# A change to a kernel

A Trainium2 kernel in raw Bass for eight cores. Each change is traced through the code before it is run; then its result is given, and at the end why.

## The inputs

From the reference program:

~~~python
kernel_name = 'mk_adj_preln_d4_adj_r2_6d0a5b'
~~~

The reference program's inputs, by name, type and shape, before any split over the cores:

~~~text
x: float32 [16, 512, 128]
adj: float32 [512, 512]
L0_gnn_W1: float32 [256, 128]
L0_gnn_b1: float32 [256]
L0_gnn_g1: float32 [256]
L0_gnn_be1: float32 [256]
L0_gnn_W2: float32 [128, 256]
L0_gnn_b2: float32 [128]
L0_gnn_g2: float32 [128]
L0_gnn_be2: float32 [128]
L1_gnn_Wg0: float32 [128, 128]
L1_gnn_bg0: float32 [128]
L1_gnn_Wg1: float32 [128, 128]
L1_gnn_bg1: float32 [128]
L1_gnn_Wih: float32 [4, 512, 128]
L1_gnn_Whh: float32 [4, 512, 128]
L1_gnn_bih: float32 [4, 512]
L1_gnn_bhh: float32 [4, 512]
L2_gnn_w1_loop: float32 [128, 128]
L2_gnn_w1_neigh: float32 [128, 128]
L2_gnn_b1: float32 [128]
L2_gnn_w2_loop: float32 [128, 128]
L2_gnn_w2_neigh: float32 [128, 128]
L2_gnn_b2: float32 [128]
L3_gnn_Wc: float32 [128, 128]
L3_gnn_bc: float32 [128]
L3_gnn_g1: float32 [128]
L3_gnn_be1: float32 [128]
L3_gnn_Wq: float32 [128, 128]
L3_gnn_Wk: float32 [128, 128]
L3_gnn_Wv: float32 [128, 128]
L3_gnn_Wo: float32 [128, 128]
L3_gnn_bo: float32 [128]
L3_gnn_g2: float32 [128]
L3_gnn_be2: float32 [128]
L3_gnn_W1: float32 [128, 256]
L3_gnn_b1: float32 [256]
L3_gnn_W2: float32 [256, 128]
L3_gnn_b2: float32 [128]
L3_gnn_g3: float32 [128]
L3_gnn_be3: float32 [128]
~~~

## The kernel

This version passes the check below. Parts that the changes do not touch are left out, as marked.

~~~python
import concourse.bass as bass
from concourse import mybir
from contextlib import ExitStack
P = 128
F32 = mybir.dt.float32
F32R = mybir.dt.float32r
ALU = mybir.AluOpType
ACT = mybir.ActivationFunctionType
X_AXIS = mybir.AxisListType.X
CORES = 8
GRAPHS, NODES, D = 16, 512, 128
OWN = GRAPHS // CORES
NT = NODES // P
HID = 256
HEADS, HD = 4, 32
EPS = 1e-5
SCALE = 1.0 / (HD ** 0.5)
SQUARINGS = 11
# ... lines 19 to 27 left out
for _name, _n in (("ident", 1), ("L0_W1", 2), ("L0_W2", 2),
# ... lines 29 to 34 left out
PAIRS = GRAPHS // 2
LN_TILES = [2 * NT] * PAIRS + [NT] * (4 * OWN) + [1] * (NT * OWN) + [NT] * OWN
LN_AT = [sum(LN_TILES[:j]) for j in range(len(LN_TILES))]
LN_L1, LN_L2, LN_L3 = PAIRS, PAIRS + OWN, PAIRS + 2 * OWN
LN_X1, LN_X2, LN_OUT = PAIRS + 3 * OWN, PAIRS + 4 * OWN, PAIRS + (4 + NT) * OWN
SECOND = list(range(OWN, GRAPHS)) + list(range(OWN))
S_SLOT, RMAX_SLOT, PA_SLOT = 2, 6, 10
CELLS = [(p, s) for p in range(1, 5) for s in range(p)]
GATES = [(0, 2, 3) if s == 0 else (0, 2, 1, 3) for _, s in CELLS]
LOADS = [(0, (gate,)) for gate in GATES[0]]
for _n in range(1, len(CELLS)):
    LOADS += [(_n, (0, 2)), (_n, (3,) if CELLS[_n][1] == 0 else (1, 3))]
# ... lines 47 to 57 stand in the diff
STACK = len(PRODUCTS) * HD
UNSTACKED = 4
PT_TURNS = 4
KEPT_BY_DVE = [q for q in range(TURNS) if q % 2 == 1]
def build(nc, d, out):
    with ExitStack() as ctx:
        v, a, g, t = nc.vector, nc.scalar, nc.gpsimd, nc.tensor
        def sb(name, shape, dt=F32, where=ctx):
            return where.enter_context(nc.sbuf_tensor(name, shape, dt))
        def sem(name):
            return ctx.enter_context(nc.semaphore(name))
        PS = ctx.enter_context(nc.psum_tensor("PS", [P, 8, NODES], F32))
        def bank(i):
            return PS[:, i, :]
        def bank_tiles(i):
            return PS[:, i, :].rearrange("p (t d) -> p t d", t=NT)
        W = sb("W", [P, NBLOCKS, P])
# ... lines 75 to 77 left out
        ones = sb("ones", [P, P])
        MHALF = sb("MHALF", [P, 2 * NT])
        X = sb("X", [P, OWN, NT, D])
        adjT = sb("adjT", [P, NT, NODES])
# ... lines 82 to 110 left out
        hn = sb("hn", [P, 2, NT, D])
# ... lines 112 to 114 left out
        rowsum, colsum, deg, dinv, rabs, any_, applied, eig_vec, trace_parts = (tiny[:, NT * i:NT * i + NT] for i in range(9))
        rmax, shift, rshift, trace, inv_trace, norm_scale, lam = (tiny[:, 9 * NT + i:9 * NT + i + 1] for i in range(7))
        den, num = (tiny[:, 9 * NT + 7 + i:9 * NT + 8 + i] for i in range(2))
        row_sums = tiny[:, 9 * NT + 9:9 * NT + 9 + NT]
# ... lines 119 to 134 left out
        with ExitStack() as late:
# ... lines 136 to 142 left out
            GA = sb("GA", [P, OWN, 4, NODES], where=late)
# ... lines 144 to 149 left out
        vec_row = GA[:, 1, 3, :]
# ... lines 151 to 153 left out
        SUM = sb("SUM", [P, TILES, HEADS])
# ... lines 155 to 180 left out
        ident = W[:, 0, :]
# ... lines 182 to 189 left out
        def row4(name):
            return row(name).unsqueeze(1).to_broadcast([P, NT, D])
        def tiles(ap):
# ... lines 193 to 199 left out
        ln_stats, ln_moments, ln_var, ln_rstd, ln_scale, ln_bias = (sem(f"ln_{n}") for n in ("stats", "moments", "var", "rstd", "scale", "bias"))
# ... lines 201 to 205 left out
        e_done, e_act, e_dve, e_trace, e_sum, e_total, e_scale, e_start, e_vec, e_row, e_den = (
            sem(f"eig_{n}") for n in ("done", "act", "dve", "trace", "sum", "total", "scale", "start", "vec", "row", "den"))
        stacked = [[sem(f"stacked{k}_{pair}") for pair in range(HEADS // 2)] for k in range(OWN)]
        nd_ok, nd_ps, two_ok, lamI_ok = (sem(n) for n in ("nd_ok", "nd_ps", "two_ok", "lamI_ok"))
# ... lines 210 to 221 left out
        f_hT, f_hF, f_half, f_c1, f_h1, f_z, f_zh, f_zl, f_c2, f_o = (
            sem(f"f_{n}") for n in ("hT", "hF", "half", "c1", "h1", "z", "zh", "zl", "c2", "o"))
# ... lines 224 to 236 left out
        def dve_moments(dve, j, src):
# ... lines 238 to 247 left out
            v.tensor_scalar(NMEAN[:, at], MV[:, at, 0], -1.0, None, ALU.mult).then_inc(ln_var, 1)
# ... lines 249 to 251 left out
        def pool_scales(pool, j):
            pool.wait_ge(ln_rstd, j + 1)
            if j < PAIRS:
                both = ln_of(RSTD, j).rearrange("p (b t) -> p b t", b=2)
                g.tensor_tensor(both, both, dinv.unsqueeze(1).to_broadcast([P, 2, NT]), ALU.mult).then_inc(ln_scale, 1)
                pool.wait_ge(ln_scale, j + 1)
            g.tensor_tensor(ln_of(NBIAS, j), ln_of(NMEAN, j), ln_of(RSTD, j), ALU.mult).then_inc(ln_bias, 1)
# ... lines 259 to 261 left out
        def act_norm_relu(act, j, first, b, dst):
            act.wait_ge(ln_bias, j + 1)
            for i in range(NT):
                last = a.activation(dst[:, i, :], x_rows(b)[:, i, :], ACT.Relu, bias=ln_of(NBIAS, j, first + i), scale=ln_of(RSTD, j, first + i))
                if j >= PAIRS and i % 2 == 1:
                    last.then_inc(own_norm, 1)
            return last
# ... lines 269 to 282 left out
        def transposes(ps, blocks):
            for i, x in enumerate(blocks):
                last = t.transpose(ps[:, i, :], x, ident)
            return last
        EIG = (6, 7)
        def eig_src(s):
            return PA if s % 2 == 0 else PB
        def eig_dst(s):
            return PB if s % 2 == 0 else PA
# ... lines 292 to 295 left out
        def act_kept(n):
            return sum(x in BLOCKS_BY_ACT for x in range(n))
        def wait_kept(eng, n):
            if act_kept(n):
                eng.wait_ge(e_act, act_kept(n))
            if n - act_kept(n):
                eng.wait_ge(e_dve, n - act_kept(n))
        def pe_half(pe, n, half):
            s, r = n // NT, n % NT
            if half == 0:
# ... lines 306 to 309 left out
                elif r >= 2:
                    if n - 2 in BLOCKS_BY_ACT:
                        pe.wait_ge(e_act, act_kept(n - 1))
                    else:
                        pe.wait_ge(e_dve, n - 1 - act_kept(n - 1))
                elif s in NORMED:
                    pe.wait_ge(e_total, NORMED.index(s) + 1)
            for m in (2 * half, 2 * half + 1):
                last = t.matmul(bank(EIG[n % 2]), eig_src(s)[:, m, r * P:(r + 1) * P], eig_src(s)[:, m, :], start=m == 0, stop=m == NT - 1)
            if half == 1:
                last.then_inc(e_done, 1)
        def pe_block(pe, n):
            pe_half(pe, n, 0)
            pe_half(pe, n, 1)
        def pe_blocks(pe, blocks):
            for n in range(*blocks):
                pe_block(pe, n)
        def pe_norm(pe, s):
            pe.wait_ge(e_trace, NORMED.index(s) + 1)
            wait_kept(pe, NT * s)
            t.matmul(bank(EIG[1])[:, 0:NT], ones[:], trace_parts, start=True, stop=True).then_inc(e_sum, 1)
        def act_block(act, n):
            s, r = n // NT, n % NT
            if s in NORMED:
# ... lines 334 to 340 stand in the diff
            for n in range(*blocks):
                if n in BLOCKS_BY_ACT:
                    act_block(act, n)
        def dve_trace(dve, s):
            wait_kept(dve, NT * s)
            for m in range(NT):
                last = v.scalar_tensor_tensor(trace_rows[:, m, :], eig_src(s)[:, m, m * P:(m + 1) * P].bitcast(F32), 1.0, ident,
                                              ALU.mult, ALU.mult, accum_out=trace_parts[:, m:m + 1])
            last.then_inc(e_trace, 1)
        def dve_scale(dve, s):
            i = NORMED.index(s)
            dve.wait_ge(e_sum, i + 1)
            v.reduce_sum(trace, bank(EIG[1])[:, 0:NT], X_AXIS).then_inc(e_total, 1)
# ... lines 354 to 356 left out
            v.scalar_tensor_tensor(norm_scale, inv_trace, 512.0, inv_trace, ALU.mult, ALU.mult).then_inc(e_scale, 1)
        def dve_block(dve, n):
            s, r = n // NT, n % NT
            if s in NORMED:
                dve.wait_ge(e_scale, 2 * NORMED.index(s) + 2)
            dve.wait_ge(e_done, n + 1)
            if s in NORMED:
                v.tensor_scalar(eig_dst(s)[:, r, :], bank(EIG[n % 2]), norm_scale, None, ALU.mult).then_inc(e_dve, 1)
            else:
                v.tensor_copy(eig_dst(s)[:, r, :], bank(EIG[n % 2])).then_inc(e_dve, 1)
        def dve_blocks(dve, blocks):
            for n in range(*blocks):
                if n not in BLOCKS_BY_ACT:
                    dve_block(dve, n)
# ... lines 371 to 376 left out
        with nc.Block() as block:
            @block.sync
            def _(sp):
                def x_load(j):
                    sp.dma_start(X[:] if j == 0 else XR[:, 2 * j - OWN:2 * j - OWN + 2], d["x"][:, 2 * j:2 * j + 2]).then_inc(x_in[j], 16)
                sp.dma_start(adjT[:], d["adjT"]).then_inc(adjT_in, 16)
# ... lines 383 to 393 left out
                sp.wait_ge(nd_ok, 1)
# ... lines 395 to 408 left out
            def _(act):
                def load_table(func):
                    a.activation(unused[:, tables[0]:tables[0] + 1], ones[:, 0:1], func)
                    tables[0] += 1
                tables = [0]
                def setup():
                    act.wait_ge(adjT_in, 16)
                    for m in range(NT):
                        a.activation(matH[:, m, :], adjT[:, m, :], ACT.Copy).then_inc(mat_hi, 1)
                def normalize(b):
# ... lines 419 to 421 left out
                    act_norm_relu(act, b // 2, NT * (b % 2), b, hn[:, b % 2]).then_inc(norm_ok, 1)
                def row_bounds(m):
                    act.wait_ge(s_ok, m + 1)
                    a.activation(PA[:, m, :], PB[:, m, :].bitcast(F32), ACT.Abs, accum_out=rabs[:, m:m + 1]).then_inc(rabs_ok, 1)
                def scaled(m):
                    act.wait_ge(rshift_ok, 1)
                    a.activation(PA[:, m, :], PB[:, m, :].bitcast(F32), ACT.Copy, scale=rshift).then_inc(pa_scaled, 1)
                def first_pass():
                    for b in range(4):
                        normalize(b)
                        if b == 1:
                            act.wait_ge(setup_sums, 3)
                            a.activation(rs_row[:], PS[0:RANK1, 6, :], ACT.Copy).then_inc(rs_ok, 1)
# ... lines 435 to 446 left out
                def second_pass():
                    act_blocks(act, E_BN1)
                    act.wait_ge(bn_affine, 1)
                    for i, b in enumerate(SECOND):
                        if i >= 2:
                            act.wait_ge(y_ok, i - 1)
                        for h in range(2):
                            last = a.activation(hr[:, i % 2, h, :], H1[:, h, b, :], ACT.Relu, bias=AFF[:, 2 + h:3 + h], scale=AFF[:, h:h + 1])
                        last.then_inc(hr_ok, 1)
                    act_block(act, E_BN2[0])
                    act.wait_ge(bn_affine, 2)
                    for k in range(OWN):
# ... lines 459 to 475 stand in the diff
                        a.activation(aggS[:, k, :], bank(3 * k), ACT.Copy).then_inc(g_kept1, 1)
                    for k in range(OWN):
                        act.wait_ge(g_w1, k + 1)
                        a.activation(HF[:, k, :], bank(3 * k + 1), ACT.Relu).then_inc(hf_ok, 1)
                def gates(k, n, js):
                    p, s = CELLS[n]
                    width = NODES // p
                    for j in js:
                        gate = GATES[n][j]
                        act.wait_ge(l_gate[k], sum(len(x) for x in GATES[:n]) + j + 1)
                        a.activation(GA[:, k, gate, 0:width], gate_bank(k, n, gate), ACT.Tanh if gate == 2 else ACT.Sigmoid,
# ... lines 487 to 501 left out
                def layer2():
                    for k in range(OWN):
                        act_block(act, E_LN2[0] + 2 * k)
                        act_norm_relu(act, LN_L2 + k, 0, k, hn[:, k])
                    for k in range(OWN):
                        act.wait_ge(f_hT, k + 1)
                        a.activation(hF[:, k, :], bank(3 * k), ACT.Copy).then_inc(f_hF, 1)
                    for k in range(OWN):
                        act.wait_ge(own_agg, OWN + k + 1)
                        a.activation(aggS[:, k, :], bank(3 * k + 1), ACT.Copy).then_inc(own_kept, 1)
                    act_block(act, E_LN2[0] + NT)
                    for k in range(OWN):
                        act.wait_ge(f_c1, k + 1)
                        a.activation(h1F[:, k, :], bank(3 * k + 2), ACT.Relu, bias=col("L2_b1")).then_inc(f_h1, 1)
                    act_block(act, E_LN2[0] + NT + 2)
# ... lines 517 to 535 stand in the diff
                        a.activation(hF[:, k, :], bank(4 * k), ACT.Copy, scale=two_over[:]).then_inc(p_xpF, 1)
                    x1_kept(0)
                    projections_kept(0)
                    load_table(ACT.Exp)
                    x1_kept(1)
                    exps(0)
                    projections_kept(1)
                    exps(1)
                def x1_kept(k):
                    act.wait_ge(p_t, k + 1)
                    a.activation(h1F[:, k, :], bank(4 * k + 2), ACT.Copy).then_inc(p_x1F, 1)
                def projections_kept(k):
                    for part in range(2):
                        act.wait_ge(p_proj, 2 * k + part + 1)
                        a.activation(qk[:, k, part, 0, :], bank(4 * k + (3, 0)[part]), ACT.Copy).then_inc(p_hi, 1)
                    act.wait_ge(p_v, k + 1)
                    a.activation(vT[:, k], bank_tiles(4 * k + 1), ACT.Copy).then_inc(p_vc, 1)
                def exps(q):
                    for h in range(2):
                        n = 2 * q + h
                        act.wait_ge(at_m, n + 1)
                        a.activation(SM[:, q % 3, h, :], SM[:, q % 3, h, :], ACT.Exp, bias=MN[:, q % 3, h:h + 1], scale=-1.0,
                                     accum_out=SUM[:, q // 2, n % HEADS:n % HEADS + 1]).then_inc(at_e, 1)
                def sums_kept(tile):
# ... lines 560 to 562 left out
                    a.activation(RF[:, tile % 2, :], bank(6 + tile % 2)[:, P:2 * P], ACT.Copy).then_inc(at_rf, 1)
                def attention():
                    for q in range(TURNS):
# ... lines 566 to 569 left out
                        for h in range(1 if q in KEPT_BY_DVE else 2):
                            act.wait_ge(at_t, 2 * q + h + 1)
                            a.activation(PT[:, q % PT_TURNS, h, :], bank(4 + h), ACT.Copy).then_inc(at_pa, 1)
                        if q + 2 < TURNS:
                            exps(q + 2)
                def feedforward():
                    for k in range(OWN):
                        act.wait_ge(m_t, k + 1)
                        a.activation(hF[:, k, :], bank(ff_bank(k, 0)), ACT.Copy).then_inc(m_xF, 1)
# ... lines 579 to 589 left out
                heads()
# ... lines 591 to 593 left out
            def _(pool):
                def low_part(b):
# ... lines 596 to 599 left out
                    g.tensor_tensor(hnL[:, b % 2], hn[:, b % 2], hnH[:, b % 2].bitcast(F32), ALU.subtract).then_inc(lo_ok, 1)
# ... lines 601 to 606 left out
                g.memset(ones[:], 1.0).then_inc(const_ok, 1)
                g.memset(MHALF[:], -0.5).then_inc(const_ok, 1)
                pool.wait_ge(const_ok, 2)
                for m in range(2, NT):
                    pool.wait_ge(mat_hi, m + 1)
                    g.tensor_tensor(matL[:, m, :], adjT[:, m, :], matH[:, m, :].bitcast(F32), ALU.subtract).then_inc(mat_lo_pool, 1)
# ... lines 613 to 622 left out
                for b in range(GRAPHS):
# ... lines 624 to 628 left out
                    if 0 <= m < NT:
                        pool.wait_ge(adj_in, 16)
                        g.tensor_tensor(PB[:, m, :], adjN[:, m, :], adjT[:, m, :], ALU.add).then_inc(s_ok, 1)
# ... lines 632 to 635 left out
                for j in range(LN_L1, LN_L2):
# ... lines 637 to 651 left out
                for i in range(TILES - 1):
# ... lines 653 to 655 left out
                    g.tensor_scalar(Z1[:, k, j, :], Z[:, k, j, :], ln_of(RSTD, LN_X2 + i), ln_of(NBIAS, LN_X2 + i), ALU.mult, ALU.add).then_inc(q_aff, 1)
                    pool.wait_ge(q_aff, i + 1)
                    g.tensor_tensor(Z1[:, k, j, :], Z1[:, k, j, :], row("L3_g2"), ALU.mult).then_inc(q_mul, 1)
# ... lines 659 to 668 left out
            def _(dve):
                count = [0]
                def step(ins):
                    count[0] += 1
                    ins.then_inc(dve_step, 1)
                    dve.wait_ge(dve_step, count[0])
# ... lines 675 to 677 left out
                def diagonal(src, lo):
                    for m in range(NT):
                        last = v.tensor_copy(matH[:, m, m * P:(m + 1) * P], src(m))
                    step(last)
# ... lines 682 to 685 left out
                def high_part(b):
# ... lines 687 to 689 left out
                    v.tensor_copy(hnH[:, b % 2], hn[:, b % 2]).then_inc(hi_ok, 1)
                def setup():
                    dve.wait_ge(adjT_in, 16)
                    step(v.reduce_sum(colsum, adjT[:], X_AXIS))
                    dve.wait_ge(vec_in, 16)
                    step(v.scalar_tensor_tensor(deg, colsum, 1.0, cols("adj_diag"), ALU.add, ALU.subtract))
                    x_moments(0)
                    dve.wait_ge(w_ident, 16)
                    for m in range(NT):
                        last = v.tensor_tensor(Dg[:, m, :], adjT[:, m, m * P:(m + 1) * P], ident, ALU.add)
                    last.then_inc(dg_ok, 1)
                    for m in range(2):
                        dve.wait_ge(mat_hi, m + 1)
                        last = v.tensor_tensor(matL[:, m, :], adjT[:, m, :], matH[:, m, :].bitcast(F32), ALU.subtract)
# ... lines 704 to 717 left out
                def bn_moments(js):
                    for j in js:
                        last = v.bn_aggr(bmv[:, j, :], bst[:, j, :, :])
                    step(last)
                    v.tensor_scalar(bve[:, js[0]:js[-1] + 1], bmv[:, js[0]:js[-1] + 1, 1], EPS, None, ALU.add).then_inc(bn_var, 1)
                def aggregated(b):
# ... lines 724 to 726 left out
                    v.tensor_tensor(aggS[:, b % 2, :], bank(b % 2), dinvB[:], ALU.mult).then_inc(agg_kept, 1)
                def eig_start(b):
# ... lines 729 to 734 left out
                    if b == RMAX_SLOT + 4:
                        dve.wait_ge(shift_ps, 1)
                        step(v.tensor_scalar(shift, bank(6)[:, P:P + 1], 1e-30, None, ALU.max))
                        v.reciprocal(rshift, shift).then_inc(rshift_ok, 1)
                    if b == PA_SLOT + NT:
                        dve.wait_ge(pa_scaled, NT)
                        for m in range(NT):
                            blk = slice(m * P, (m + 1) * P)
                            last = v.tensor_tensor(PA[:, m, blk], PA[:, m, blk].bitcast(F32), ident, ALU.add)
                        last.then_inc(pa_ok, 1)
                def first_pass():
# ... lines 746 to 763 left out
                    step(v.tensor_tensor(AFF[:, 0:2], bve[:, 0:2], cols("L0_g1"), ALU.mult))
                    step(v.tensor_tensor(AFF[:, 2:4], bmv[:, 0:2, 0], AFF[:, 0:2], ALU.mult))
                    v.tensor_tensor(AFF[:, 2:4], cols("L0_be1"), AFF[:, 2:4], ALU.subtract).then_inc(bn_affine, 1)
                    dve_blocks(dve, E_BN1)
                def mask(part):
                    if part == 0:
                        step(v.tensor_scalar(NB[:], adjN[:], 0.0, None, ALU.is_gt))
                    if part == 1:
                        step(v.reduce_max(any_, NB[:], X_AXIS))
                    if part == 2:
                        step(v.tensor_scalar(NB[:], NB[:], 1.0, 1e9, ALU.subtract, ALU.mult))
                    if part == 3:
                        for m in range(NT):
                            v.tensor_scalar(NB[:, m, :], NB[:, m, :], any_[:, m:m + 1], None, ALU.mult)
                        v.tensor_scalar(NS[:], any_, -SCALE, None, ALU.mult).then_inc(mask_ok, 1)
                def rank1_factors(part):
                    if part == 0:
                        dve.wait_ge(rs_ok, 1)
                        v.tensor_scalar(sign[:], ident[0:RANK1, 0:RANK1], -2.0, 1.0, ALU.mult, ALU.add)
                        v.tensor_copy(one_rows[:], ones[0:2, :])
                        v.tensor_copy(bias_high[:], ROW[0:RANK1, 0:len(RANK1_ROWS), :])
                        step(v.tensor_copy(rs_high[:], rs_row[:]))
                    if part == 1:
                        v.tensor_scalar(bias_signed[:], bias_high[:].bitcast(F32), sign[:, 1:2], None, ALU.mult)
                        step(v.tensor_scalar(rs_signed[:], rs_high[:].bitcast(F32), sign[:, 2:3], None, ALU.mult))
                    if part == 2:
                        v.scalar_tensor_tensor(flat(bias_rows[:]), flat(ROW[0:RANK1, 0:len(RANK1_ROWS), :]), ident[0:RANK1, 1:2], flat(bias_signed[:]),
                                               ALU.mult, ALU.add)
                        v.scalar_tensor_tensor(sum_rows[:], rs_row[:], ident[0:RANK1, 2:3], rs_signed[:], ALU.mult, ALU.add).then_inc(rank1_ok, 1)
                def second_pass():
                    dve.wait_ge(agg_ok, GRAPHS)
                    diagonal(lambda m: adjT[:, m, m * P:(m + 1) * P], adj_lo)
# ... lines 796 to 804 left out
                    step(v.tensor_tensor(bmean[:, 2:3], bmv[:, 2:3, 0], col("L0_b2"), ALU.add))
                    step(v.tensor_tensor(bmean[:, 2:3], col("L0_b2"), bmean[:, 2:3], ALU.subtract))
                    dve.wait_ge(bn_rstd, 2)
                    step(v.tensor_tensor(AFF[:, 4:5], bve[:, 2:3], col("L0_g2"), ALU.mult))
                    step(v.tensor_tensor(AFF[:, 5:6], bmean[:, 2:3], AFF[:, 4:5], ALU.mult))
                    v.tensor_tensor(AFF[:, 5:6], AFF[:, 5:6], col("L0_be2"), ALU.add).then_inc(bn_affine, 1)
                    dve_block(dve, E_BN2[0] + 1)
                    dve_block(dve, E_BN2[0] + 3)
                    for k in range(OWN):
# ... lines 814 to 820 stand in the diff
                def rows_split(layer, k):
                    for half in range(2):
                        rows = slice(2 * half, 2 * half + 2)
                        dve.wait_ge(own_norm, 2 * (OWN * layer + k) + half + 1)
                        v.tensor_copy(hnH[:, k, rows], hn[:, k, rows]).then_inc(own_hi, 1)
                        dve.wait_ge(own_hi, 2 * (OWN * layer + k) + half + 1)
# ... lines 827 to 838 stand in the diff
                    p, s = CELLS[n]
                    width = NODES // p
                    gate, cc = GA[:, k, :, 0:width], CC[:, k, 0:width]
                    done = sum(len(x) for x in GATES[:n])
                    dve.wait_ge(l_act[k], done + 2)
                    if s == 0:
                        v.tensor_tensor(cc, gate[:, 0], gate[:, 2], ALU.mult).then_inc(l_c[k], 1)
                    else:
                        v.tensor_tensor(IG[:, k, 0:width], gate[:, 0], gate[:, 2], ALU.mult)
                        dve.wait_ge(l_act[k], done + 3)
                        step(v.tensor_tensor(FC[:, k, 0:width], gate[:, 1], cc, ALU.mult))
                        v.tensor_tensor(cc, IG[:, k, 0:width], FC[:, k, 0:width], ALU.add).then_inc(l_c[k], 1)
                def hidden(k, n):
# ... lines 852 to 856 left out
                    v.tensor_tensor(dst, GA[:, k, 3, 0:width], TC[:, k, 0:width], ALU.mult).then_inc(l_h[k], 1)
                def lstm_blocks(slot):
                    for i in range(*halves_before(slot)):
                        if i % 2 == 1:
                            dve_blocks(dve, (E_LSTM[0] + i // 2, E_LSTM[0] + i // 2 + 1))
                def lstm():
# ... lines 863 to 869 left out
                        cell_state(1, n)
                    dve_trace(dve, NORMED[1])
                    hidden(1, len(CELLS) - 1)
                    for k in range(OWN):
                        dve.wait_ge(rows_T, OWN + k + 1)
                        v.tensor_tensor(X[:, k], X[:, k], bank_tiles(RING * k), ALU.add).then_inc(x_ok, 1)
                        own_moments(LN_L2, k)
# ... lines 877 to 892 stand in the diff
                    rows_split(1, 1)
                    for k in range(OWN):
                        v.scalar_tensor_tensor(X[:, k], hn[:, k], 0.5, X[:, k], ALU.mult, ALU.add).then_inc(f_half, 1)
                    dve_block(dve, E_LN2[0] + NT + 1)
# ... lines 897 to 925 stand in the diff
                    v.tensor_scalar(two_over[:], two_over[:], 2.0, None, ALU.mult).then_inc(two_ok, 1)
                def head_moments(k):
                    dve.wait_ge(p_wc, k + 1)
                    dve_moments(dve, LN_X1 + k, lambda i: bank_tiles(4 * k + 1)[:, i, :])
                def head_gain(k):
                    dve.wait_ge(ln_moments, LN_X1 + k + 1)
                    for i in range(NT):
                        last = v.scalar_tensor_tensor(x1[:, k, i, :], bank_tiles(4 * k + 1)[:, i, :], MV[:, LN_AT[LN_X1 + k] + i, 0:1],
                                                      row("L3_g1"), ALU.subtract, ALU.mult)
                    last.then_inc(p_mul, 1)
                def head_rows(k):
                    dve.wait_ge(p_mul, k + 1)
                    dve.wait_ge(ln_rstd, LN_X1 + k + 1)
                    for i in range(NT):
                        last = v.scalar_tensor_tensor(x1[:, k, i, :], x1[:, k, i, :], ln_of(RSTD, LN_X1 + k, i), row("L3_be1"), ALU.mult, ALU.add)
                    step(last)
                    v.scalar_tensor_tensor(x1[:, k], x1[:, k], 0.0, hn[:, k], ALU.max, ALU.add).then_inc(p_x1, 1)
# ... lines 943 to 946 left out
                def heads():
                    head_moments(0)
                    head_gain(0)
                    head_rows(0)
                    head_moments(1)
                    head_gain(1)
                    low_parts(0)
                    head_rows(1)
                    dve.wait_ge(mask_ok, 1)
                    for q in range(2):
                        mask_scores(q)
                    low_parts(1)
                def mask_scores(q):
# ... lines 960 to 962 left out
                    for h in range(2):
                        dve.wait_ge(at_s, 2 * q + h + 1)
                        v.tensor_tensor_reduce(out=SM[:, q % 3, h, :], in0=bank(2 * (q % 2) + h), in1=NB[:, j, :], scale=NS[:, j:j + 1],
                                               scalar=3e38, op0=ALU.add, op1=ALU.min, accum_out=MN[:, q % 3, h:h + 1]).then_inc(at_m, 1)
                def sums(tile):
                    dve.wait_ge(at_e, HEADS * (tile + 1))
                    step(v.reciprocal(RS[:, tile], SUM[:, tile]))
                    if tile >= 2:
                        dve.wait_ge(at_rt, tile - 1)
                    v.tensor_copy(RB[:, tile % 2], RS[:, tile, :].unsqueeze(2).to_broadcast([P, HEADS, HD])).then_inc(at_rb, 1)
                def output(tile):
# ... lines 974 to 976 left out
                    v.tensor_tensor(oT[:, tile % 2, :], bank(6 + tile % 2)[:, 0:P], RF[:, tile % 2, :], ALU.mult).then_inc(at_o, 1)
# ... lines 978 to 984 left out
                def attention():
# ... lines 986 to 1004 left out
                    step(v.scalar_tensor_tensor(tile, Z[:, OWN - 1, NT - 1, :], MV[:, LN_AT[LN_X2 + TILES - 1], 0:1], row("L3_g2"),
                                                ALU.subtract, ALU.mult))
                    dve.wait_ge(ln_rstd, LN_X2 + TILES)
                    v.scalar_tensor_tensor(x1[:, OWN - 1, NT - 1, :], tile, ln_of(RSTD, LN_X2 + TILES - 1), row("L3_be2"),
                                           ALU.mult, ALU.add).then_inc(q_last, 1)
                def feedforward():
                    for k in range(OWN):
                        dve.wait_ge(m_w2, k + 1)
                        dve.wait_ge(x2b_ok, NT * (k + 1))
                        step(v.tensor_tensor(Z[:, k], bank_tiles(ff_bank(k, 3)), x2b[:, k], ALU.add))
                        dve_moments(dve, LN_OUT + k, lambda i: Z[:, k, i, :])
                        for i in range(NT):
                            last = v.scalar_tensor_tensor(Z1[:, k, i, :], Z[:, k, i, :], MV[:, LN_AT[LN_OUT + k] + i, 0:1], row("L3_g3"), ALU.subtract, ALU.mult)
                        step(last)
                        dve.wait_ge(xb_ok, k + 1)
                        dve.wait_ge(ln_rstd, LN_OUT + k + 1)
                        for i in range(NT):
                            last = v.scalar_tensor_tensor(Z[:, k, i, :], Z1[:, k, i, :], ln_of(RSTD, LN_OUT + k, i), X[:, k, i, :], ALU.mult, ALU.add)
# ... lines 1023 to 1032 left out
                heads()
# ... lines 1034 to 1036 left out
            def _(pe):
                def setup():
                    pe.wait_ge(const_ok, 2)
                    pe.wait_ge(adjT_in, 16)
                    for i in range(NT):
                        for m in range(NT):
                            last = t.matmul(bank(6)[:, i:i + 1], adjT[:, m, i * P:(i + 1) * P], ones[:, 0:1], start=m == 0, stop=m == NT - 1)
# ... lines 1044 to 1046 left out
                    for m in range(NT):
                        last = t.matmul(bank(7)[:, m * P:(m + 1) * P], dinv[:, m:m + 1].to_broadcast([P, P]), ident, start=True, stop=True)
                    last.then_inc(setup_sums, 1)
                    pe.wait_ge(rowsum_ok, 1)
                    for m in range(NT):
                        last = t.matmul(PS[0:RANK1, 6, m * P:(m + 1) * P], rowsum[:, m:m + 1].to_broadcast([P, RANK1]), ident, start=True, stop=True)
# ... lines 1053 to 1058 left out
                def eig_start(b):
                    if b == RMAX_SLOT + 1:
                        pe.wait_ge(rs_ok, 1)
                        pe.wait_ge(rmax_ok, 1)
                        t.transpose(PS[0:1, 6, 0:P], rmax, ident).then_inc(rmaxT_ok, 1)
                    if b == RMAX_SLOT + 3:
                        pe.wait_ge(c11_ok, 1)
                        t.matmul(bank(6)[:, P:P + 1], ones[0:1, :], c11[:, 0:1], start=True, stop=True).then_inc(shift_ps, 1)
                def first_pass():
# ... lines 1068 to 1071 left out
                    for b in range(GRAPHS):
                        pe.wait_ge(agg_kept, b + 1)
                        if b >= 2:
                            pe.wait_ge(h_kept, b - 1)
                        for h in range(2):
                            last = t.matmul(bank(2 + 2 * (b % 2) + h), w("L0_W1", h), aggS[:, b % 2, :], start=True, stop=True)
                        last.then_inc(h_ok, 1)
                        if b + 2 < GRAPHS:
# ... lines 1080 to 1087 stand in the diff
                            pe.wait_ge(bn2_stats, i - 3)
                        to = bank(i % 4 if i < GRAPHS - OWN else 4 + i - (GRAPHS - OWN))
                        for h in range(2):
                            last = t.matmul(to, w("L0_W2", h), hr[:, i % 2, h, :], start=h == 0, stop=h == 1)
                        last.then_inc(y_ok, 1)
                    pe_blocks(pe, E_BN2)
                    for k in range(OWN):
                        pe.wait_ge(yaff_ok, k + 1)
                        transposes(bank_tiles(3 * k), [yaff[:, k, i * P:(i + 1) * P] for i in range(NT)]).then_inc(rows_T, 1)
                def layer1():
# ... lines 1098 to 1119 stand in the diff
                        t.matmul(bank(3 * k + 1), w("L1_Wg1"), aggS[:, k, :], start=False, stop=True).then_inc(g_w1, 1)
                    pe_norm(pe, NORMED[0])
                def x_part(k, n, between=None):
                    p, s = CELLS[n]
                    if p == 1:
                        pe.wait_ge(hf_ok, k + 1)
                        src = HF[:, k, :]
                    else:
# ... lines 1128 to 1150 left out
                def lstm_halves(slot):
                    for i in range(*halves_before(slot + 1)):
                        pe_half(pe, E_LSTM[0] + i // 2, i % 2)
                def lstm():
# ... lines 1155 to 1171 left out
                    for k in range(OWN):
                        pe.wait_ge(l_h[k], len(CELLS))
                        transposes(bank_tiles(RING * k), [LG[:, k, i * P:(i + 1) * P] for i in range(NT)]).then_inc(rows_T, 1)
                        if k == 0:
                            pe_norm(pe, NORMED[1])
                def layer2():
                    pe_blocks(pe, (E_LN2[0], E_LN2[0] + NT))
                    pe.wait_ge(x_ok, 2 * OWN)
                    for k in range(OWN):
                        pe.wait_ge(own_norm, 2 * (OWN + k + 1))
                        transposes(bank_tiles(3 * k), [hn[:, k, i, :] for i in range(NT)]).then_inc(f_hT, 1)
                        over_nodes_split(bank(3 * k + 1), hnH[:, k], hnL[:, k], pe=pe, parts=2 * (OWN + k)).then_inc(own_agg, 1)
                    n = E_LN2[0] + NT
                    pe_block(pe, n)
                    for k in range(OWN):
# ... lines 1187 to 1190 left out
                        pe_block(pe, n + 1 + k)
                    for k in range(OWN):
                        pe.wait_ge(f_h1, k + 1)
                        to_node_major(bank_tiles(3 * k), h1F[:, k, :], w("L2_w2_neigh")).then_inc(f_z, 1)
                        if k == 0:
                            pe_block(pe, n + 3)
                    for k in range(OWN):
                        t.matmul(bank(3 * k + 1), w("L2_w2_loop"), h1F[:, k, :], start=True, stop=False)
                        if k == 0:
                            pe_norm(pe, NORMED[2])
                        pe_block(pe, n + 4 + k)
                    for k in range(OWN):
                        pe.wait_ge(f_zl, k + 1)
                        over_nodes_split(bank(3 * k + 1), zH[:, k], zL[:, k], start=False).then_inc(f_c2, 1)
                        pe_block(pe, n + 6 + k)
# ... lines 1206 to 1221 stand in the diff
                            last = t.matmul(bank(4 * k)[:, m * P:(m + 1) * P], hn[:, k, m, :], lamI[:], start=False, stop=m == NT - 1)
                        last.then_inc(p_xp, 1)
                    for k in range(OWN):
                        t.matmul(bank_tiles(4 * k + 1), one_rows[:], bias_of("L3_bc", 2).unsqueeze(1).to_broadcast([2, NT, D]), start=True, stop=False)
                        pe.wait_ge(p_xpF, k + 1)
                        to_node_major(bank_tiles(4 * k + 1), hF[:, k, :], w("L3_Wc"), biased=True).then_inc(p_wc, 1)
                    for k in range(OWN):
                        if k == 0:
                            keep_warm(bank(6), 8)
                        pe.wait_ge(p_x1, k + 1)
                        transposes(bank_tiles(4 * k + 2), [x1[:, k, i, :] for i in range(NT)]).then_inc(p_t, 1)
                        if k == 0:
                            keep_warm(bank(3), 4)
                        else:
                            scores(1)
                        pe.wait_ge(p_x1F, k + 1)
                        for part, name in enumerate(("L3_Wq", "L3_Wk")):
                            t.matmul(bank(4 * k + (3, 0)[part]), w(name), h1F[:, k, :], start=True, stop=True).then_inc(p_proj, 1)
                        to_node_major(bank_tiles(4 * k + 1), h1F[:, k, :], w("L3_Wv")).then_inc(p_v, 1)
                        if k == 0:
                            keep_warm(bank(6), 4)
                            pe.wait_ge(p_lo, 2)
                            pe.wait_ge(p_vc, 1)
                            scores(0)
                def keep_warm(ps, products):
                    for _ in range(products):
                        t.matmul(ps[:, 0:P], ones[:], ident, start=True, stop=True)
# ... lines 1249 to 1282 left out
                def sums_T(tile):
                    pe.wait_ge(at_rb, tile + 1)
                    t.transpose(bank(6 + tile % 2)[:, P:2 * P], RB[:, tile % 2].rearrange("p h e -> p (h e)"), ident).then_inc(at_rt, 1)
# ... lines 1286 to 1337 left out
                heads()
                attention()
                feedforward()
def shared_inputs(inputs):
# ... lines 1342 to 1346 left out
    blocks = {"ident": np.eye(P, dtype=np.float32)}
    for name, n in ((n, BLOCKS[n][1]) for n in BLOCKS if n != "ident"):
# ... lines 1349 to 1358 left out
    return {
        "adjN": np.ascontiguousarray(adj.reshape(NT, P, NODES).transpose(1, 0, 2)),
        "adjT": np.ascontiguousarray(adj.T.reshape(NT, P, NODES).transpose(1, 0, 2)),
# ... lines 1362 to 1385 left out
~~~

## The check

Each version is built for the chip and then run in the instruction-level simulator with its race detector on. The run must end, and the outputs must be finite and agree with the reference within bounds. A version can fail by a data race, a semaphore race, a deadlock, NaN or inf, wrong values, a read of memory that it has not written, or a refusal by the build. The simulator fills memory that was never written with NaN and refuses most reads of bytes that still belong to an earlier tile.

## Change 1, to the kernel above

~~~diff
--- before.py
+++ after.py
@@ -47,11 +47,11 @@
 GATES_UP_TO = [sum(len(gates) for _, gates in LOADS[:i + 1]) for i in range(len(LOADS))]
 RING = 3
 PACKED = (3, 4)
-E_BN1, E_BN2, E_LN1, E_LSTM, E_LN2, E_LN3 = (0, 4), (4, 8), (8, 16), (16, 28), (28, 40), (40, 44)
-NORMED = (4, 7, 9)
+E_BN1, E_BN2, E_LN1, E_G1, E_LSTM, E_LN2 = (0, 6), (6, 10), (10, 16), (16, 20), (20, 32), (32, 44)
+NORMED = (5, 8, 10)
 LSTM_HALVES = [2, 2, 2, 0, 2, 2, 2, 1, 1, 2, 0, 2, 2, 0, 1, 1, 2, 0, 0, 0]
 assert sum(LSTM_HALVES) == 2 * (E_LSTM[1] - E_LSTM[0])
-BLOCKS_BY_ACT = [n for n in range(NT * SQUARINGS) if n >= E_LN3[0] or n % 2 == 0 and not E_LSTM[0] <= n < E_LSTM[1]]
+BLOCKS_BY_ACT = [0, 1, 2, 3, 6, 8, 10, 11, 12, 14, 16, 18] + [n for n in range(*E_LN2) if n % 2 == 0 or n >= NT * (SQUARINGS - 1)]
 TILES = OWN * NT
 TURNS = 2 * TILES
 PRODUCTS = ((1, 0), (0, 1), (0, 0))
@@ -334,7 +334,7 @@
                 act.wait_ge(e_scale, 2 * NORMED.index(s) + 2)
             act.wait_ge(e_done, n + 1)
             if s == SQUARINGS - 1:
-                a.activation(eig_dst(s)[:, r, :], bank(EIG[n % 2]), ACT.Copy, accum_out=row_sums[:, r:r + 1]).then_inc(e_act, 1)
+                a.activation(eig_dst(s)[:, r, :], bank(EIG[n % 2]), ACT.Copy, scale=norm_scale, accum_out=row_sums[:, r:r + 1]).then_inc(e_act, 1)
             else:
                 a.activation(eig_dst(s)[:, r, :], bank(EIG[n % 2]), ACT.Copy, scale=norm_scale if s in NORMED else 1.0).then_inc(e_act, 1)
         def act_blocks(act, blocks):
@@ -459,17 +459,18 @@
                         a.activation(yaff[:, k, :], bank(4 + k), ACT.Identity, bias=AFF[:, 5:6], scale=AFF[:, 4:5]).then_inc(yaff_ok, 1)
                     act_block(act, E_BN2[0] + 2)
                 def layer1():
-                    for k in range(OWN):
-                        act_block(act, E_LN1[0] + 2 * k)
-                        act_norm_relu(act, LN_L1 + k, 0, k, hn[:, k])
+                    act_blocks(act, (E_LN1[0], E_LN1[0] + 4))
+                    act_norm_relu(act, LN_L1, 0, 0, hn[:, 0])
+                    act_blocks(act, (E_LN1[0] + 4, E_LN1[1]))
+                    act_norm_relu(act, LN_L1 + 1, 0, 1, hn[:, 1])
                     for k in range(OWN):
                         act.wait_ge(own_agg, k + 1)
                         a.activation(aggS[:, k, :], bank(3 * k + 1), ACT.Copy).then_inc(own_kept, 1)
-                    act_block(act, E_LN1[0] + NT)
+                    act_block(act, E_G1[0])
                     for k in range(OWN):
                         act.wait_ge(g_w0, k + 1)
                         a.activation(h1H[:, k, :], bank(3 * k + 2), ACT.Relu).then_inc(g_h1h, 1)
-                    act_block(act, E_LN1[0] + NT + 2)
+                    act_block(act, E_G1[0] + 2)
                     load_table(ACT.Sigmoid)
                     for k in range(OWN):
                         act.wait_ge(g_agg1, k + 1)
@@ -517,19 +518,18 @@
                     for k in range(OWN):
                         act.wait_ge(f_z, k + 1)
                         a.activation(flat(zH[:, k]), bank(3 * k), ACT.Copy).then_inc(f_zh, 1)
-                    act_block(act, E_LN2[0] + 2 * NT)
+                    act_blocks(act, (E_LN2[0] + 2 * NT, E_LN2[0] + 2 * NT + 2))
                     for k in range(OWN):
                         act.wait_ge(f_c2, k + 1)
                         a.activation(oF[:, k, :], bank(3 * k + 1), ACT.Relu, bias=col("L2_b2")).then_inc(f_o, 1)
-                    act_block(act, E_LN2[0] + 2 * NT + 2)
+                        act_block(act, E_LN2[0] + 2 * NT + 2 + k)
                 def heads():
-                    act_blocks(act, E_LN3)
-                    act_norm_relu(act, LN_L3, 0, 0, hn[:, 0])
                     act.wait_ge(e_vec, 1)
                     a.activation(vec_row, bank(EIG[1]), ACT.Copy).then_inc(e_row, 1)
                     act.wait_ge(e_row, 1)
                     a.activation(GA[:, 1, 2, :], vec_row, ACT.Square, accum_out=den).then_inc(e_den, 1)
-                    act_norm_relu(act, LN_L3 + 1, 0, 1, hn[:, 1])
+                    for k in range(OWN):
+                        act_norm_relu(act, LN_L3 + k, 0, k, hn[:, k])
                     for k in range(OWN):
                         act.wait_ge(two_ok, 1)
                         act.wait_ge(p_xp, k + 1)
@@ -814,7 +814,7 @@
                         dve.wait_ge(rows_T, k + 1)
                         v.tensor_tensor(X[:, k], X[:, k], bank_tiles(3 * k), ALU.add).then_inc(x_ok, 1)
                         own_moments(LN_L1, k)
-                    dve_block(dve, E_LN1[0] + 1)
+                    dve_block(dve, E_LN1[0] + 3)
                 def own_moments(ln, k):
                     dve.wait_ge(x_ok, ln - LN_L1 + k + 1)
                     dve_moments(dve, ln + k, lambda i: X[:, k, i, :])
@@ -827,12 +827,12 @@
                         v.tensor_tensor(hnL[:, k, rows], hn[:, k, rows], hnH[:, k, rows].bitcast(F32), ALU.subtract).then_inc(own_lo, 1)
                 def layer1():
                     rows_split(0, 0)
-                    dve_block(dve, E_LN1[0] + 3)
+                    dve_block(dve, E_LN1[0] + 5)
                     rows_split(0, 1)
                     for k in range(OWN):
                         dve.wait_ge(g_h1h, k + 1)
                         v.scalar_tensor_tensor(h1L[:, k, :], bank(3 * k + 2), 0.0, h1H[:, k, :].bitcast(F32), ALU.max, ALU.subtract).then_inc(g_h1l, 1)
-                        dve_block(dve, E_LN1[0] + NT + 2 * k + 1)
+                        dve_block(dve, E_G1[0] + 2 * k + 1)
                     dve_trace(dve, NORMED[0])
                     dve_scale(dve, NORMED[0])
                 def cell_state(k, n):
@@ -877,16 +877,14 @@
                         if k == 0:
                             dve_scale(dve, NORMED[1])
                     dve_block(dve, E_LN2[0] + 1)
-                def vector_applied(tiles):
-                    if tiles[0] == 0:
+                def vector_applied(m):
+                    if m == 0:
                         dve.wait_ge(e_row, 1)
-                    for m in tiles:
-                        v.scalar_tensor_tensor(GA[:, 0, m, :], vec_row, 1.0, adjT[:, m, :], ALU.mult, ALU.mult, accum_out=applied[:, m:m + 1])
-                        last = v.scalar_tensor_tensor(GA[:, 1, 0, m * P:(m + 1) * P], vec_row[:, m * P:(m + 1) * P], 1.0, ident, ALU.mult, ALU.mult,
-                                                      accum_out=eig_vec[:, m:m + 1])
-                    if tiles[-1] == NT - 1:
+                    last = v.scalar_tensor_tensor(GA[:, 0, m, :], vec_row, 1.0, adjT[:, m, :], ALU.mult, ALU.mult, accum_out=applied[:, m:m + 1])
+                    if m == NT - 1:
                         step(last)
-                        v.scalar_tensor_tensor(GA[:, 1, 1, 0:NT], applied, 1.0, eig_vec, ALU.mult, ALU.mult, accum_out=num).then_inc(nd_ok, 1)
+                        dve.wait_ge(e_vec, 2)
+                        v.scalar_tensor_tensor(GA[:, 1, 1, 0:NT], applied, 1.0, bank(EIG[0])[:, 0:2 * NT:2], ALU.mult, ALU.mult, accum_out=num).then_inc(nd_ok, 1)
                 def layer2():
                     rows_split(1, 0)
                     dve_block(dve, E_LN2[0] + 3)
@@ -897,29 +895,30 @@
                     for k in range(OWN):
                         dve.wait_ge(f_zh, k + 1)
                         v.tensor_tensor(flat(zL[:, k]), bank(3 * k), flat(zH[:, k].bitcast(F32)), ALU.subtract).then_inc(f_zl, 1)
-                        dve_block(dve, E_LN2[0] + NT + 3 + 2 * k)
                         if k == 0:
+                            dve_block(dve, E_LN2[0] + NT + 3)
                             dve_trace(dve, NORMED[2])
                             dve_scale(dve, NORMED[2])
-                    dve_block(dve, E_LN2[0] + 2 * NT + 3)
                     for k in range(OWN):
                         dve.wait_ge(rows_T, 2 * OWN + k + 1)
                         dve.wait_ge(f_half, k + 1)
                         v.scalar_tensor_tensor(X[:, k], bank_tiles(3 * k + 2), 0.5, X[:, k], ALU.mult, ALU.add).then_inc(x_ok, 1)
                         if k == 0:
                             own_moments(LN_L3, 0)
+                            dve.wait_ge(e_act, act_kept(E_LN2[1]))
+                            v.tensor_copy(start_vec[:], row_sums).then_inc(e_start, 1)
                 def laplacian():
                     own_moments(LN_L3, 1)
-                    dve.wait_ge(e_act, act_kept(E_LN3[1]))
-                    v.tensor_copy(start_vec[:], row_sums).then_inc(e_start, 1)
                     rows_split(2, 0)
-                    vector_applied((0, 1))
+                    vector_applied(0)
+                    vector_applied(1)
                     rows_split(2, 1)
-                    vector_applied((2, 3))
+                    vector_applied(2)
+                    vector_applied(3)
                     dve.wait_ge(nd_ps, 1)
                     dve.wait_ge(e_den, 1)
                     step(v.reciprocal(lam, den))
-                    step(v.tensor_tensor(lam, lam, bank(EIG[0])[:, 0:1], ALU.mult))
+                    step(v.tensor_tensor(lam, lam, bank(EIG[0])[:, 2 * NT:2 * NT + 1], ALU.mult))
                     step(v.tensor_scalar(lam, lam, 1e-8, None, ALU.add))
                     v.tensor_scalar(lamI[:], ident, lam, -0.5, ALU.mult, ALU.mult).then_inc(lamI_ok, 1)
                     step(v.reciprocal(two_over[:], lam))
@@ -1080,8 +1079,8 @@
                             aggregate(b + 2)
                         eig_start(b)
                 def second_pass():
+                    pe_blocks(pe, E_BN1)
                     pe.wait_ge(h_kept, GRAPHS)
-                    pe_blocks(pe, E_BN1)
                     for i in range(GRAPHS):
                         pe.wait_ge(hr_ok, i + 1)
                         if 4 <= i < GRAPHS - OWN:
@@ -1098,22 +1097,22 @@
                     pe.wait_ge(adj_lo, 1)
                     pe.wait_ge(w_late, 16)
                     pe.wait_ge(yaff_ok, OWN)
-                    pe_blocks(pe, (E_LN1[0], E_LN1[0] + NT))
+                    pe_blocks(pe, E_LN1)
                     for k in range(OWN):
                         over_nodes_split(bank(3 * k + 1), hnH[:, k], hnL[:, k], pe=pe, parts=2 * k).then_inc(own_agg, 1)
-                    pe_block(pe, E_LN1[0] + NT)
+                    pe_block(pe, E_G1[0])
                     pe.wait_ge(rank1_ok, 1)
                     for k in range(OWN):
                         for i in range(NT):
                             t.matmul(bank_tiles(3 * k + 2)[:, i, :], sum_rows[:, i * P:(i + 1) * P], bias_of("L1_bg0"), start=i == 0, stop=False)
                         pe.wait_ge(own_kept, k + 1)
                         to_node_major(bank_tiles(3 * k + 2), aggS[:, k, :], w("L1_Wg0"), biased=True).then_inc(g_w0, 1)
-                        pe_block(pe, E_LN1[0] + NT + 1 + k)
+                        pe_block(pe, E_G1[0] + 1 + k)
                     for k in range(OWN):
                         pe.wait_ge(g_h1l, k + 1)
                         over_nodes_split(bank(3 * k), tiles(h1H[:, k, :]), tiles(h1L[:, k, :])).then_inc(g_agg1, 1)
                         if k == 0:
-                            pe_block(pe, E_LN1[0] + NT + 3)
+                            pe_block(pe, E_G1[0] + 3)
                     for k in range(OWN):
                         t.matmul(bank(3 * k + 1), bias_of("L1_bg1"), sum_rows[:], start=True, stop=False)
                         pe.wait_ge(g_kept1, k + 1)
@@ -1206,16 +1205,23 @@
                     for k in range(OWN):
                         pe.wait_ge(f_o, k + 1)
                         transposes(bank_tiles(3 * k + 2), [oF[:, k, i * P:(i + 1) * P] for i in range(NT)]).then_inc(rows_T, 1)
-                    pe_blocks(pe, E_LN3)
-                def heads():
+                    eig_vector()
+                    keep_warm(bank(0), 8)
+                def eig_vector():
+                    power = eig_src(SQUARINGS)
                     pe.wait_ge(e_start, 1)
                     for m in range(NT):
-                        last = t.matmul(bank(EIG[1]), start_vec[:, m:m + 1].to_broadcast([P, P]), eig_src(SQUARINGS)[:, m, :], start=m == 0, stop=m == NT - 1)
+                        last = t.matmul(bank(EIG[1]), start_vec[:, m:m + 1].to_broadcast([P, P]), power[:, m, :], start=m == 0, stop=m == NT - 1)
                     last.then_inc(e_vec, 1)
+                    for r in range(NT):
+                        for m in range(NT):
+                            last = t.matmul(bank(EIG[0])[:, 2 * r:2 * r + 2], power[:, m, r * P:(r + 1) * P], start_vec[:, m:m + 1].to_broadcast([P, 2]), start=m == 0, stop=m == NT - 1)
+                    last.then_inc(e_vec, 1)
+                def heads():
                     for k in range(OWN):
                         over_nodes_split(bank(4 * k), hnH[:, k], hnL[:, k], stop=False, pe=pe, parts=2 * (2 * OWN + k))
                     pe.wait_ge(nd_ok, 1)
-                    t.matmul(bank(EIG[0])[:, 0:1], ones[:], num, start=True, stop=True).then_inc(nd_ps, 1)
+                    t.matmul(bank(EIG[0])[:, 2 * NT:2 * NT + 1], ones[:], num, start=True, stop=True).then_inc(nd_ps, 1)
                     pe.wait_ge(lamI_ok, 1)
                     for k in range(OWN):
                         for m in range(NT):
~~~

### Trace

1. Hunks in order.
   - Constants: E_BN1 (0,6), E_BN2 (6,10), E_LN1 (10,16), E_G1 (16,20), E_LSTM (20,32), E_LN2 (32,44). NORMED is (5,8,10), with a new BLOCKS_BY_ACT.
   - `act_block`: last square scaled by `norm_scale`.
   - ACT layer1, layer2, heads: blocks regrouped; `vec_row` and `den` come before the L3 norms.
   - DVE second_pass and layer1: block indices. `vector_applied(m)` drops `eig_vec` and reads bank 6 after `e_vec` 2. Layer2 takes the `start_vec` copy; `lam` reads column 8.
   - PE: `pe_blocks(E_BN1)` precedes the `h_kept` wait; layer1 indices; new `eig_vector` (banks 7 and 6) and `keep_warm(bank(0), 8)`; `nd_ps` product goes to column 8.

2. Is each block evacuated exactly once, in order?
   - ACT: 0-3; 6; 8; 10, 11, 12; 14; 16; 18; 32; 34; 36; 38; 40, 41; 42; 43. That is the list's 20 entries.
   - DVE: 4, 5; 7; 9; 13; 15; 17; 19; 20-31 in the LSTM; 33; 35; 37; 39.
   - PE: 0-5, 6-9, 10-15, 16, 17, 18, 19, 20-31, 32-35, 36, 37, 38, 39, 40, 41, 42, 43.
   The sets are disjoint and cover 44. LSTM_HALVES sums to 24, twice 12.

3. Do the counted waits match? Block 6 (r=2) needs block 4, a DVE block: `n - 1 - act_kept(n - 1)` = 5 - 4 = 1, DVE's first. Block 19 needs 17: 18 - 11 = 7, and 4, 5, 7, 9, 13, 15, 17 are seven. Block 42 needs 40: `act_kept(41)` = 17, which counts block 40. Each names the right increment.

4. What did the moved `h_kept` wait protect? It still stands before the loop writing banks 0 to 5. Blocks 0-5 use banks 6 and 7. Bank 6 was last read for `shift`, which leads to `rshift_ok`, ACT's `scaled`, `pa_scaled`, `pa_ok`. The r=0 waits are in left-out lines, but block 0's source PA is final only at `pa_ok`, and the old `h_kept` wait did not stand for DVE's diagonal addition as printed. The `dinv` product in bank 7 must be consumed before `dinvB` serves `aggregated`, and PE has waited for `agg_kept`. No printed line opens a conflict.

5. Can the early passes stall? ACT evacuates 0-3 before its `bn_affine` wait, and those depend only on PE. PE's block 4 needs those four. DVE gives `bn_affine` 1 and then takes 4 and 5; nothing in PE's blocks 0-5 needs them kept. Block 6, after the i loop, needs block 4 kept, and block 7 needs block 5. Block 8 needs 6 (ACT, before its `bn_affine` 2 wait) and 7 (DVE, after giving `bn_affine` 2). The order is acyclic.

6. Layer1: ACT takes 10, 11, 12, then norm 0. Does block 14 on ACT hang before norm 1? PE's 14 needs only 12, so `e_done` reaches 15. PE's 15 needs DVE's 13, placed at the end of second_pass, after moments that depend on `rows_T` already issued. DVE then splits rows of norm 0 and takes 15. Block 16 needs 14 and 15. Blocks 17 and 18 follow the two `g_w0` products; ACT takes 16 before waiting for those, and 18 after. DVE takes 17 after `h1L` of k=0 and 19 after k=1, while PE issues 19 after `g_h1l` 1. This closes.

7. Layer2's normalization at s=10. DVE, after `f_zl` 1, takes 39, then `dve_trace` waits for 40 blocks: ACT's 38 precedes `f_zh`, so it is there. PE, after 39 and `f_z` 2, runs `pe_norm` and raises `e_sum` to 3. `dve_scale` then supplies the two `e_scale` steps to 6; the left-out lines hold the first of the two, as the unchanged `2 * index + 2` demands. ACT takes 40 and 41. PE's 41 overwrites bank 7 only past `e_total` 3. DVE proceeds to `f_zl` 2. ACT's `f_c2` 1, block 42, `f_c2` 2, block 43 match PE's order. `norm_scale` of s=8 is not overwritten early: `pe_norm(10)` waits for all 40 blocks.

8. Values: do five unnormalized squarings overflow? With PA shifted by its row bound, eigenvalues lie near [0,2]; power 32 is at most about 2^32 and its square 2^64, far below fp32's limit. A trace up to 2^41 gives an inverse square 2^-82, normal. After a scale of 512/trace² the values are at most about 512, and two squarings give 2^36, squared 2^72. The last result ends at most about 512. `lam` is a ratio, so the extra scale cancels. The Trainium skill's activation table page puts accumulation after the function, so `row_sums` holds scaled sums too.

9. `eig_vector`: who orders it? DVE in layer2 k=0 waits `act_kept(44)` = 20, copies `row_sums`, raises `e_start`. PE waits `e_start`, so PB (`eig_src(11)`) is complete and banks 6 and 7 have been read. The `rows_T` transposes for both k precede it and do not need it. Four products fill bank 7, `e_vec` 1.
   Bank 6 columns 0:2, 2:4, 4:6, 6:8 follow. Does each `start` destroy a finished group? By the Trainium skill's PSUM page, it clears bits over the bank, not data, and the groups run one after another. Output [P,2] has lhsT [128,128] and moving [128,2] of one `start_vec` column; its dtype line is left out, but it was paired with the same power matrix before. Result is element rP+p of the vector, duplicated; `0:2*NT:2` gives [P,4] like `applied`.

10. The reader waits `e_vec` 2; the two increments come from PE in order. The instruction has one PSUM tensor and one SBUF tensor. `step(last)` precedes it, covering `applied` on the in-order DVE. PE writes column 8 only after `nd_ok`, hence after that read; DVE reads column 8 after `nd_ps`. ACT reads bank 7 while PE fills bank 6, separate banks.

11. `keep_warm(bank(0), 8)`: bank 0 last held `f_z` for k=0, read by ACT (`f_zh`) and then DVE (`f_zl`), and PE waited for `f_zl`. Heads restarts the bank with its own products. The helper is defined before the calls at the end.

12. Heads: ACT waits `e_vec` 1 before the norms. `e_start` precedes DVE's k=1 work and needs no L3 norm, so no cycle. `vec_row` in GA is written after DVE's LSTM reads, through `e_start`. `rows_split(2,0)` waits norms that follow `den`; `vector_applied(0)` waits `e_row`. PE's `over_nodes_split` then gets its parts.

13. Weighing: counts, order and magnitudes close. The riskiest new access is DVE's strided read of bank 6, closed by `dve.wait_ge(e_vec, 2)` and by `nd_ok` before the next write. Residual risk lies in the width-2 broadcast operand and left-out lines. The forecast is a pass.

Verdict before the run: it passes the check (chance of passing: 86 in 100).

### Result

The version passed the check. It also gave the right result on a Trainium2 chip.

## Why change 1 passed

A near version failed with a data race:

~~~text
PsumBankConflict: PSUM bank conflict (core 0): PE WRITE(PS) and the earlier DVE READ(PS) both use PSUM bank 5, partitions 0-31, and nothing orders them: the earlier instruction is DVE instruction #477 and engine PE is only synchronized with DVE instructions through #476.
[cut]
~~~

From that version to this one:

~~~diff
--- before.py
+++ after.py
@@ -1207,5 +1207,5 @@
                         transposes(bank_tiles(3 * k + 2), [oF[:, k, i * P:(i + 1) * P] for i in range(NT)]).then_inc(rows_T, 1)
                     eig_vector()
-                    keep_warm(bank(5), 8)
+                    keep_warm(bank(0), 8)
                 def eig_vector():
                     power = eig_src(SQUARINGS)
~~~

The place where this could most easily have broken is the filler matmuls after `eig_vector()`. The last DVE signal that PE holds there is `pe.wait_ge(e_start, 1)`. DVE raises `e_start` inside `if k == 0:`, so its k=1 addition, `v.scalar_tensor_tensor(X[:, k], bank_tiles(3 * k + 2), 0.5, ...)`, comes afterwards. It reads bank 3·1+2 = 5.

`keep_warm(bank(5), 8)` therefore wrote a bank that DVE might still be reading. The message names PE's write, a DVE read and bank 5. Instruction #477 is likely that k=1 addition, and #476 likely the `start_vec` copy with `e_start`, the last DVE instruction PE was synchronized with.

`keep_warm(bank(0), 8)` keeps this right. In layer2, bank 0 last held `f_z` for k=0. ACT copied it into `zH`; DVE waited for `f_zh` before reading the bank for `zL`, and PE passed `pe.wait_ge(f_zl, k + 1)` long before the filler. Both readers are covered by that wait. The next printed use of bank 0 is PE's own, in heads.

The deciding rule comes from the message: a PE write and a DVE read of one PSUM bank and quadrant need an order. The Trainium skill's PSUM page agrees and tells of a collision error. No chip run of the near version is shown.

The trace in hindsight. The forecast was right. Step 11 decided it, closing `keep_warm(bank(0), 8)` with the `f_zl` wait. Step 12 held the other half, "`e_start` precedes DVE's k=1 work", but did not connect it with bank 5. Recounts hold: 20 ACT and 24 DVE blocks; 5 - 4 = 1, 18 - 11 = 7 and `act_kept(41)` = 17; the last `e_scale` is 6. Step 4 leans on left-out lines for the r=0 waits and the consumers of `dinv`, step 7 for the first `e_scale` increment, and step 9 for the dtype of `start_vec`. The pass settles, for the check, step 9's two-column broadcast operand and the left-out waits; the chip run gave the right result too.

To carry over. When filler matmuls are added behind a signal that was moved earlier, take the PSUM bank they write and check that its last reader on each engine comes before a signal PE has already waited for. A signal raised in the first trip of a loop says nothing of reads in the next trip.
